# A change to a kernel

A Trainium2 kernel in raw Bass. Each change is traced through the code before it is run; then its result is given, and at the end why.

## The inputs

From the reference program:

~~~python
kernel_name = 'mk_macaron_d4_jaxref_r8_d9d932'
~~~

The reference program's inputs, by name, type and shape:

~~~text
L0_attn_x: float32 [4, 512, 128]
L0_attn_qkv_w: float32 [384, 128]
L0_attn_qkv_b: float32 [384]
L0_attn_proj_w: float32 [128, 128]
L0_attn_proj_b: float32 [128]
L0_attn_rel_pos_emb: float32 [255, 128]
L0_ffn_gate_w: float32 [8, 128]
L0_ffn_w1: float32 [8, 128, 512]
L0_ffn_b1: float32 [8, 512]
L0_ffn_w2: float32 [8, 512, 128]
L0_ffn_b2: float32 [8, 128]
L1_attn_Wq1: float32 [64, 128]
L1_attn_Wk1: float32 [64, 128]
L1_attn_Wq2: float32 [128, 128]
L1_attn_Wk2: float32 [128, 128]
L1_attn_Wv: float32 [128, 128]
L1_attn_Wo: float32 [128, 128]
L1_attn_bo: float32 [128]
L1_ffn_gate_weight: float32 [8, 128]
L1_ffn_w_gate: float32 [8, 64, 128]
L1_ffn_w_up: float32 [8, 64, 128]
L1_ffn_w_down: float32 [8, 128, 64]
L1_ffn_ws_gate: float32 [128, 128]
L1_ffn_ws_up: float32 [128, 128]
L1_ffn_ws_down: float32 [128, 128]
L2_attn_W_in: float32 [128, 256]
L2_attn_b_in: float32 [256]
L2_attn_W_out: float32 [128, 128]
L2_attn_b_out: float32 [128]
L2_ffn_w_gate: float32 [8, 128]
L2_ffn_w_in: float32 [8, 512, 128]
L2_ffn_w_out: float32 [8, 128, 512]
L3_attn_ln_gamma: float32 [128]
L3_attn_ln_beta: float32 [128]
L3_attn_W_qkv: float32 [384, 128]
L3_attn_b_qkv: float32 [384]
L3_attn_W_out: float32 [128, 128]
L3_attn_b_out: float32 [128]
L3_ffn_wg: float32 [128, 8]
L3_ffn_w1: float32 [8, 128, 512]
L3_ffn_b1: float32 [8, 512]
L3_ffn_w2: float32 [8, 512, 128]
L3_ffn_b2: float32 [8, 128]
~~~

## The kernel

This version passes the check below. Parts that the changes do not touch are left out, as marked.

~~~python
from contextlib import ExitStack
import concourse.bass as bass
from concourse import mybir
from concourse.bass import IndirectOffsetOnAxis
F32 = mybir.dt.float32
BF16 = mybir.dt.bfloat16
F16 = mybir.dt.float16
U32 = mybir.dt.uint32
ALU = mybir.AluOpType
ACT = mybir.ActivationFunctionType
AX = mybir.AxisListType.X
P = 128
B, T, D = 4, 512, 128
TOKENS = B * T
TILES = TOKENS // P
GROUP = T // P
E = 8
HID = 512
CH = HID // P
HEADS, HD = 16, 8
EPS = 1e-5
CAP0 = -(-5 * TOKENS // (4 * E))
CAP3 = 2 * -(-TOKENS // E)
OUT_OF_BOUNDS = 1.0e6
MASKED = -1.0e30
F16_LEAST = -65504.0
def semaphores(g, name):
    def sem(n):
        g.spent.append((name, g.nc.alloc_semaphore(f"{name}_{n}")))
        return g.spent[-1][1]
    return sem
def clear_semaphores(g, kept=()):
# ... lines 33 to 38 stand in the diff
        self.rstd, self.xn = sem("ln_rstd"), sem("ln_rows")
        self.xnt_psum, self.xnt = sem("ln_rows_transposed"), sem("ln_columns")
        self.twice = twice
        self.gate = gate
        if gate is not None:
            self.logits_psum, self.logits = sem("ln_logits_psum"), sem("ln_logits")
        if twice:
            self.inner_var, self.affine = sem("ln_inner_var"), sem("ln_affine")
def ln_stats(g, v, s, b, src=None):
    ln_tile_stats(g, v, s, b, src)
    ln_moments(g, v, s, b)
def ln_tile_stats(g, v, s, b, src=None):
    src = g.x if src is None else src
    for i in range(GROUP * b, GROUP * (b + 1)):
        g.nc.vector.bn_stats(g.stats[:, i, :], src[:, i, 0:D]).then_inc(s.stats, 1)
def ln_moments(g, v, s, b):
    nc = g.nc
    v.wait_ge(s.stats, GROUP * (b + 1))
    for i in range(GROUP * b, GROUP * (b + 1)):
        nc.vector.bn_aggr(g.moments[:, i, :], g.stats[:, i, :]).then_inc(s.moments, 1)
    v.wait_ge(s.moments, GROUP * (b + 1))
    nc.vector.tensor_scalar(g.var_eps[:, GROUP * b:GROUP * (b + 1)],
                            g.moments[:, GROUP * b:GROUP * (b + 1), 1],
                            EPS, None, ALU.add).then_inc(s.var_eps, 1)
def ln_rstd(g, pool, s, b):
    cols = slice(GROUP * b, GROUP * (b + 1))
    pool.wait_ge(s.var_eps, b + 1)
    g.nc.gpsimd.tensor_tensor(g.rstd[:, cols], g.var_eps[:, cols], g.neg_half[:, cols],
                              ALU.pow).then_inc(s.rstd, 1)
def ln_rows(g, v, s, b, src=None):
    src = g.x if src is None else src
    v.wait_ge(s.rstd, b + 1)
    for i in range(GROUP * b, GROUP * (b + 1)):
        g.nc.vector.tensor_scalar(g.xn[:, i, 0:D], src[:, i, 0:D], g.moments[:, i, 0:1],
                                  g.rstd[:, i:i + 1], ALU.subtract, ALU.mult).then_inc(s.xn, 1)
class TwofoldNorm:
    def __init__(self, g, sb, s):
# ... lines 76 to 88 left out
    def roots(self, pool, b):
# ... lines 90 to 92 left out
        g.nc.gpsimd.tensor_tensor(self.rstd[:, :, cols], self.var[:, :, cols],
                                  g.neg_half[:, None, cols].to_broadcast([P, 2, GROUP]), ALU.pow).then_inc(s.rstd, 1)
    def rows(self, v, b):
        g, nc, s, cols = self.g, self.g.nc, self.s, slice(GROUP * b, GROUP * (b + 1))
        v.wait_ge(s.rstd, b + 1)
        for i in range(GROUP * b, GROUP * (b + 1)):
            nc.vector.tensor_scalar(g.xn[:, i, 0:D], g.x[:, i, :], g.moments[:, i, 0:1], self.rstd[:, 1, i:i + 1],
                                    ALU.subtract, ALU.mult).then_inc(s.xn, 1)
# ... lines 101 to 103 left out
    def residual(self, act, b):
        g, s = self.g, self.s
        act.wait_ge(s.xn, GROUP * (b + 1))
# ... lines 107 to 110 left out
def ln_transpose(g, pe, s, b, bank, one_bank=False):
    pe.wait_ge(s.xn, GROUP * (b + 1))
    if one_bank and b >= 1:
        pe.wait_ge(s.xnt if s.gate is None else s.logits, b)
    for j in range(GROUP):
        mm = g.nc.tensor.transpose(bank[:, j * P:(j + 1) * P], g.xn[:, GROUP * b + j, 0:D], g.ident[:])
# ... lines 117 to 151 left out
def write_untaken(g, queue, mixtures):
    for n in mixtures:
        rows = g.dispatched[n]
        queue.dma_start(rows.rearrange("(p j) d -> p j d", p=P),
                        g.untaken[:, None, :].to_broadcast([P, rows.shape[0] // P, D + 1])).then_inc(g.untaken_written[n], 16)
def zero_returned(g, queue, half):
    rows = g.returned[half * TOKENS:(half + 1) * TOKENS, :]
    queue.dma_start(rows.rearrange("(p j) d -> p j d", p=P),
                    g.untaken[:, None, 0:D].to_broadcast([P, TILES, D])).then_inc(g.returned_zeroed, 16)
def setup(g, beside):
    nc = g.nc
    with ExitStack() as ctx:
        sem = semaphores(g, "setup")
# ... lines 165 to 189 left out
        def _(act):
# ... lines 191 to 194 left out
            nc.scalar.copy(g.xn[:, :, D], g.token[:, 0:TILES])
# ... lines 196 to 212 left out
        def _(pool):
# ... lines 214 to 225 left out
            after(nc.gpsimd.tensor_copy(g.identb[:], g.ident[:]))
# ... lines 227 to 233 left out
            for part, unit in enumerate((RelativeBias.UNIT, 1.0)):
                for half in range(2):
                    rows = slice(HALF * half, HALF * half + HALF)
                    after(nc.gpsimd.affine_select(out=beside.flips[rows, part], in_=beside.flips[rows, part], compare_op=ALU.not_equal,
                                                  fill=unit, base=1 - P, pattern=[[HALF, 2], [1, P]], channel_multiplier=1))
            after(nc.gpsimd.memset(g.expert_selector[:], 0.0))
            chunks = g.expert_selector[:].rearrange("p c (h r) -> p c h r", h=2)
            for part in range(PARTS):
                after(nc.gpsimd.affine_select(out=chunks, in_=chunks, compare_op=ALU.not_equal, fill=1.0,
                                              base=-part * E, pattern=[[-2, E // 2], [-1, 2], [0, P // 2]], channel_multiplier=1))
            after(nc.gpsimd.memset(g.mask_kq[:], 0.0))
            after(nc.gpsimd.affine_select(out=g.mask_kq[:], in_=g.mask_kq[:], compare_op=ALU.is_ge, fill=MASKED,
                                          base=0, pattern=[[1, P]], channel_multiplier=-1))
            after(nc.gpsimd.memset(g.mask_qk[:], 0.0))
            after(nc.gpsimd.affine_select(out=g.mask_qk[:], in_=g.mask_qk[:], compare_op=ALU.is_ge, fill=MASKED,
                                          base=0, pattern=[[-1, P]], channel_multiplier=1))
def first_max(g, after, scores, best, work, onehot):
    for step in range(5):
        after(first_max_step(g, step, scores, best, work, onehot, g.tie[:]))
def first_max_step(g, step, scores, best, work, onehot, tie):
    v, tiles = g.nc.vector, scores.shape[1]
    wide = [P, tiles, E]
    if step == 0:
        return v.tensor_reduce(best, scores, axis=AX, op=ALU.max)
    if step == 1:
        return v.tensor_tensor(work, scores, best[:, :, None].to_broadcast(wide), ALU.is_equal)
    if step == 2:
        return v.tensor_tensor(work, work, g.rev[:, 0:tiles, :], ALU.mult)
    if step == 3:
        return v.tensor_reduce(tie, work, axis=AX, op=ALU.max)
    return v.tensor_tensor(onehot, work, tie[:, :, None].to_broadcast(wide), ALU.is_equal)
class Routing:
    CHOOSE, PLACE = 5, 7
    def __init__(self, g, ctx, name, n, choices, cap):
        sem = semaphores(g, name)
        sb = lambda n, shape, dt=F32: ctx.enter_context(g.nc.sbuf_tensor(f"{name}_{n}", shape, dt))
        self.g, self.choices, self.cap = g, choices, cap
        self.slots, self.dispatched, self.untaken_written = E * cap, g.dispatched[n], g.untaken_written[n]
        self.step, self.chosen, self.counted, self.taken, self.slots_ready, self.scattered = (sem(n) for n in (
            "routing_step", "chosen", "ranks_counted", "ranks_taken", "slots", "scattered"))
        self.steps = 0
        picks = choices * TILES
        self.best, self.tie = sb("best", [P, choices, TILES]), sb("expert_from_last", [P, choices, TILES])
# ... lines 277 to 282 stand in the diff
        self.steps += 1
        ins.then_inc(self.step, 1)
    def own_last(self, v):
        if self.steps:
            v.wait_ge(self.step, self.steps)
    def choose_step(self, v, step, c, b):
        g = self.g
        group = slice(GROUP * b, GROUP * (b + 1))
        self.own_last(v)
        if step == 0 and c == 1:
            v.wait_ge(self.chosen, self.choices * b + 1)
            self.mark(g.nc.vector.scalar_tensor_tensor(self.rest[:], self.hot[:, 0, group, :], MASKED, g.logits[:, group, :],
                                                       ALU.mult, ALU.add))
            self.own_last(v)
        ins = first_max_step(g, step, g.logits[:, group, :] if c == 0 else self.rest[:], self.best[:, c, group], self.work[:],
                             self.hot[:, c, group, :], self.tie[:, c, group])
        if step == self.CHOOSE - 1:
            ins.then_inc(self.chosen, 1)
        else:
            self.mark(ins)
    def choose(self, v, c, b):
        for step in range(self.CHOOSE):
            self.choose_step(v, step, c, b)
    def count(self, pe, b, bank):
        g, nc = self.g, self.g.nc
        pe.wait_ge(self.chosen, self.choices * b + 1)
        group = slice(GROUP * b, GROUP * (b + 1))
        nc.tensor.matmul(bank[:, 0:GROUP * E], g.beforeb[:], self.hot[:, 0, group, :].rearrange("p k e -> p (k e)"),
                         start=True, stop=False)
        for k in range(GROUP * (b + 1) - 1):
            t = max(0, k + 1 - GROUP * b)
            mm = nc.tensor.matmul(bank[:, t * E:GROUP * E], g.onesb[:],
                                  self.hot[:, 0, k:k + 1, :].to_broadcast([P, GROUP - t, E]),
                                  start=False, stop=k == GROUP * (b + 1) - 2)
        mm.then_inc(self.counted, 1)
    def count_second(self, pe, bank):
        g, nc = self.g, self.g.nc
        for k in range(TILES):
            if k % GROUP == 0:
                pe.wait_ge(self.chosen, 2 * (k // GROUP) + 1)
            nc.tensor.matmul(bank[:, 0:TILES * E], g.onesb[:], self.hot[:, 0, k:k + 1, :].to_broadcast([P, TILES, E]),
                             start=k == 0, stop=False)
        pe.wait_ge(self.chosen, 2 * B)
        nc.tensor.matmul(bank[:, 0:TILES * E], g.beforeb[:], self.hot[:, 1, :, :].rearrange("p k e -> p (k e)"),
                         start=False, stop=False)
        for k in range(TILES - 1):
            mm = nc.tensor.matmul(bank[:, (k + 1) * E:TILES * E], g.onesb[:],
                                  self.hot[:, 1, k:k + 1, :].to_broadcast([P, TILES - 1 - k, E]),
                                  start=False, stop=k == TILES - 2)
        mm.then_inc(self.counted, 1)
    def place_step(self, v, step, c, first, tiles, bank):
        ops = self.g.nc.vector
        nth = (first + tiles) // GROUP + c
        mine, here = slice(c * TILES + first, c * TILES + first + tiles), slice(first, first + tiles)
        self.own_last(v)
        if step == 0:
            self.mark(ops.tensor_scalar(self.base[:, mine], self.tie[:, c, here], -float(self.cap),
                                        float(self.slots) - OUT_OF_BOUNDS, ALU.mult, ALU.add))
        elif step == 1:
            v.wait_ge(self.chosen, self.choices * ((first + tiles) // GROUP - 1) + c + 1)
            v.wait_ge(self.counted, nth)
            ops.tensor_tensor(self.product[:, 0:tiles, :], bank[:, 0:tiles * E].rearrange("p (k e) -> p k e", e=E),
                              self.hot[:, c, here, :], ALU.mult).then_inc(self.taken, 1)
        elif step == 2:
            v.wait_ge(self.taken, nth)
            self.mark(ops.tensor_reduce(self.rank[:, mine], self.product[:, 0:tiles, :], axis=AX, op=ALU.add))
        elif step == 3:
            self.mark(ops.tensor_scalar(self.keep[:, mine], self.rank[:, mine], float(self.cap), None, ALU.is_lt))
        elif step == 4:
            self.mark(ops.tensor_tensor(self.slot[:, mine], self.base[:, mine], self.rank[:, mine], ALU.add))
        elif step == 5:
            self.mark(ops.tensor_tensor(self.slot[:, mine], self.slot[:, mine], self.keep[:, mine], ALU.mult))
        else:
            ops.tensor_scalar(self.scatter_i[:, mine], self.slot[:, mine], OUT_OF_BOUNDS, None, ALU.add
                              ).then_inc(self.slots_ready, 1)
# ... lines 358 to 369 stand in the diff
                in_=rows[:, k, :], in_offset=None,
                bounds_check=self.slots - 1, oob_is_err=False).then_inc(self.scattered, 16)
def moe_capacity(g, name, routing, routed, w1, b1, w2, b2, last=False, twice=False, gate=None, beside=None, prefetch=None,
                 products=None, follow=None):
    nc = g.nc
    choices, cap, dispatched = routing.choices, routing.cap, routing.dispatched
    full, rest = cap // P, cap % P
    sizes = [P] * full + [rest] * (rest > 0)
    nt = len(sizes)
    picks = choices * TILES
    tile_loads = 1 + (rest > 0)
    with ExitStack() as ctx:
        sem = semaphores(g, name)
        sb = lambda n, shape, dt=F32: ctx.enter_context(nc.sbuf_tensor(f"{name}_{n}", shape, dt))
        ln = None if last else LayerNormSems(sem, twice, gate)
        small_loaded = sem("biases_loaded")
        w_loaded = [sem("w_loaded0"), sem("w_loaded1")]
        d_loaded = [sem("slots_loaded0"), sem("slots_loaded1")]
        route, exp_in, exp_out = sem("route"), sem("exp_in"), sem("exp_out")
        dt_psum, dt_ready = sem("slots_transposed"), sem("slot_columns")
# ... lines 390 to 395 stand in the diff
        xn2 = sb("second_rows", [P, TILES, D + 1]) if choices == 2 else None
        b1_sb = sb("b1", [P, E * CH])
        b2_sb = sb("b2", [P, E, D])
        w1_sb = [sb(f"w1_{i}", [P, HID]) for i in range(2)]
        w2_sb = [sb(f"w2_{i}", [P, CH, D]) for i in range(2)]
        d_sb = [sb(f"slots_{i}", [P, nt, D + 1]) for i in range(2)]
        dt_sb = [sb(f"slot_columns_{i}", [P, cap]) for i in range(2)]
        h_sb = [sb(f"hidden_{i}", [P, CH, cap]) for i in range(2)]
        o_sb = [sb(f"out_{i}", [P, nt, D]) for i in range(2)]
        slot_token = [sb(f"slot_tokens_{i}", [P, nt], U32) for i in range(2)]
        logits = g.logits
        best, keep = routing.best, routing.keep
        expd = sb("expd", [P, TILES, E])
        gates = sb("gates", [P, choices, TILES])
        denom = sb("denom", [P, TILES])
        weight = sb("weight", [P, picks])
        back = sb("back", [P, picks, D])
        twofold = TwofoldNorm(g, sb, ln) if twice else None
        xnt_bank = [g.bank[0], g.bank[1]]
        rank_bank = g.bank[2:7]
        to_route = range(routed, B)
        h_bank = g.bank[2:6]
        o_bank = g.bank[6:8]
        last_bank = [g.bank[7], g.bank[6], g.bank[0], g.bank[1]]
        block = ctx.enter_context(nc.Block(no_gpsimd_drain=True))
        @block.sync
        def _(sp):
            if prefetch:
                prefetch.load(sp)
            sp.dma_start(b1_sb[:], b1).then_inc(small_loaded, 16)
            sp.dma_start(b2_sb[:], b2.rearrange("e d -> (e d)").partition_broadcast(P)).then_inc(small_loaded, 16)
            def load_weights(e, i):
                sp.dma_start(w1_sb[i][:], w1[bass.ds(e * P, P), :]).then_inc(w_loaded[i], 16)
                sp.dma_start(w2_sb[i][:], w2[bass.ds(e * HID, HID), :].rearrange("(c p) d -> p c d", p=P)
                             ).then_inc(w_loaded[i], 16)
            def load_slots(e, i):
                sp.dma_start(d_sb[i][:, 0:full, :],
                             dispatched[bass.ds(e * cap, full * P), :].rearrange("(t p) d -> p t d", p=P)
# ... lines 434 to 439 left out
            sp.wait_ge(routing.scattered, 16 * picks)
# ... lines 441 to 449 left out
            for i in range(2):
                sp.wait_ge(stored[i], 16 * nt * (E // 2))
            for b in range(B):
                for c in range(choices):
# ... lines 454 to 457 left out
            if follow:
                follow.first_operands(sp)
            if last:
                for b in range(B):
                    sp.wait_ge(added, choices * GROUP * (b + 1))
                    sp.dma_start(g.out[b * T:(b + 1) * T, :].rearrange("(i p) d -> p i d", p=P),
                                 g.x[:, GROUP * b:GROUP * (b + 1), :]).then_inc(x_stored, 16)
                sp.wait_ge(x_stored, 16 * B)
        @block.tensor
        def _(pe):
            for b in to_route:
                routing.count(pe, b, rank_bank[b])
            if choices == 2:
                routing.count_second(pe, rank_bank[B])
            pe.wait_ge(routing.taken, B + choices - 1)
            def turn_slots(e, i, nth):
                pe.wait_ge(d_loaded[i], 16 * tile_loads * nth)
                for t, n in enumerate(sizes):
                    mm = nc.tensor.transpose(xnt_bank[i][:, t * P:t * P + n], d_sb[i][0:n, t, 0:D], g.ident[0:n, 0:n])
                mm.then_inc(dt_psum, 1)
            def hidden(e, i, nth):
                pe.wait_ge(dt_ready, e + 1)
                pe.wait_ge(w_loaded[i], 32 * nth)
                for c in range(CH):
                    nc.tensor.matmul(h_bank[c][:, 0:cap], w1_sb[i][:, c * P:(c + 1) * P], dt_sb[i][:],
                                     start=True, stop=True).then_inc(h_psum, 1)
            def output(e, i):
                for c in range(CH):
                    pe.wait_ge(h_ready, CH * e + c + 1)
                    for t, n in enumerate(sizes):
                        mm = nc.tensor.matmul(o_bank[i][0:n, t * D:(t + 1) * D],
                                              h_sb[i][:, c, t * P:t * P + n], w2_sb[i][:, c, :],
                                              start=(c == 0 and t == 0), stop=(c == CH - 1), skip_group_check=True)
                mm.then_inc(o_psum, 1)
            def last_output(e, i):
                pe.wait_ge(h_ready, CH * (e + 1))
                for t, n in enumerate(sizes):
                    if t == 1:
                        pe.wait_ge(o_ready, e + 2)
                    for c in range(CH):
                        mm = nc.tensor.matmul(last_bank[t][0:n, 0:D],
# ... lines 499 to 504 stand in the diff
                    hidden(2 * k + i, i, k + 1)
                    turn_slots(2 * k + i + 1, 1 - i, k + 1 + i)
                    pe.wait_ge(o_ready, 2 * k + i + 1)
                    output(2 * k + i, i)
            for e in (E - 2, E - 1):
                hidden(e, e % 2, E // 2)
                if e == E - 2:
                    turn_slots(E - 1, 1, E // 2)
                pe.wait_ge(o_ready, e + 1)
                (output if e == E - 2 else last_output)(e, e % 2)
            if products:
                pe.wait_ge(dt_ready, E)
# ... lines 517 to 526 stand in the diff
        def _(act):
            if beside:
                beside.load_tiles(act)
            if products:
                products.load(act)
            if choices == 2:
                nc.scalar.copy(xn2[:, :, 0:D], g.xn[:, :, 0:D])
                nc.scalar.copy(xn2[:, :, D], g.token[:, TILES:2 * TILES]).then_inc(numbered, 1)
            act.wait_ge(exp_in, 1)
            nc.scalar.activation(expd[:] if choices == 1 else expd[:, :, 0], expd[:] if choices == 1 else expd[:, :, 0],
                                 ACT.Exp).then_inc(exp_out, 1)
            act.wait_ge(small_loaded, 32)
            def copy_columns(e, i):
                act.wait_ge(dt_psum, e + 1)
                nc.scalar.copy(dt_sb[i][:], xnt_bank[i][:, 0:cap]).then_inc(dt_ready, 1)
            def hidden(e, i):
                for c in range(CH):
                    act.wait_ge(h_psum, CH * e + c + 1)
                    nc.scalar.activation(h_sb[i][:, c, :], h_bank[c][:, 0:cap], ACT.Relu,
                                         bias=b1_sb[:, bass.ds(e * CH + c, 1)]).then_inc(h_ready, 1)
            copy_columns(0, 0)
            with act.Fori(0, E // 2 - 1) as k:
                for i in range(2):
                    hidden(2 * k + i, i)
                    copy_columns(2 * k + i + 1, 1 - i)
            hidden(E - 2, 0)
            copy_columns(E - 1, 1)
            hidden(E - 1, 1)
            if products:
                products.copy(act, xnt_bank)
            if beside:
                act.wait_ge(beside.tiled, 16 * 4 * (BIAS_PARTS + 1))
            if follow:
                for b in range(B):
                    ln_columns(g, act, ln, b, g.bank[2 + b])
                    if b == 0:
                        follow.take(act, o_bank)
                    if b == 1:
                        follow.middle(act)
                    if twice:
                        twofold.residual(act, b)
            elif not last:
                ln_columns_and_logits(g, act, ln, range(B), lambda b: g.bank[2 + b])
        @block.vector
        def _(v):
# ... lines 572 to 576 left out
            nc.vector.memset(g.spare[:], 0.0).then_inc(o_ready, 2)
            for b in to_route:
                routing.choose(v, 0, b)
                if choices == 2:
                    routing.choose(v, 1, b)
                routing.place(v, 0, GROUP * b, GROUP, rank_bank[b])
            if choices == 2:
                routing.place(v, 1, 0, TILES, rank_bank[B])
            if choices == 1:
                nc.vector.tensor_tensor(expd[:], logits[:], best[:, 0, :, None].to_broadcast([P, TILES, E]),
# ... lines 587 to 598 left out
            if follow:
                follow.scale_bias(v)
            v.wait_ge(small_loaded, 32)
            for e in range(E):
                i, nth = e % 2, e // 2 + 1
                if e >= 2:
                    v.wait_ge(stored[i], 16 * nt * (nth - 1))
                v.wait_ge(d_loaded[i], 16 * tile_loads * nth)
                if rest:
                    nc.vector.tensor_copy(slot_token[i][0:rest, full:nt], d_sb[i][0:rest, full:nt, D])
                nc.vector.tensor_copy(slot_token[i][:, 0:full], d_sb[i][:, 0:full, D]).then_inc(numbers_ready, 1)
                if e == E - 1:
                    for t, m in enumerate(sizes):
                        v.wait_ge(o_psum, e + t + 1)
                        nc.vector.tensor_tensor(o_sb[i][0:m, t, :], last_bank[t][0:m, 0:D], b2_sb[0:m, e, :],
                                                ALU.add).then_inc(o_ready, 1)
                    continue
                v.wait_ge(o_psum, e + 1)
                if rest:
                    nc.vector.tensor_tensor(o_sb[i][0:rest, full, :], o_bank[i][0:rest, full * D:(full + 1) * D],
                                            b2_sb[0:rest, e, :], ALU.add)
                nc.vector.tensor_tensor(o_sb[i][:, 0:full, :], o_bank[i][:, 0:full * D].rearrange("p (t d) -> p t d", d=D),
                                        b2_sb[:, e:e + 1, :].to_broadcast([P, full, D]), ALU.add).then_inc(o_ready, 1)
            def add_rows(b):
                v.wait_ge(returned[b], 16 * choices)
                for c in range(choices):
                    if c:
                        v.wait_ge(added, (choices * b + c) * GROUP)
                    for j in range(GROUP * b, GROUP * (b + 1)):
                        k = c * TILES + j
                        nc.vector.scalar_tensor_tensor(g.x[:, j, :], back[:, k, :], weight[:, k:k + 1],
                                                       g.x[:, j, :], ALU.mult, ALU.add).then_inc(added, 1)
            for b in range(B + 1):
                if b < B:
                    add_rows(b)
                    if not last:
                        v.wait_ge(added, choices * GROUP * (b + 1))
                        if twice:
                            twofold.stats(v, b)
                        else:
                            ln_stats(g, v, ln, b)
                if not last and 0 <= b - 1 < B:
                    if twice:
                        twofold.rows(v, b - 1)
                    else:
                        ln_rows(g, v, ln, b - 1)
# ... lines 645 to 654 stand in the diff
                    pool.wait_ge(o_ready, e + 3 + (t if e == E - 1 else 0))
                    nc.gpsimd.indirect_dma_start(
                        out=g.returned[0:choices * TOKENS, :],
                        out_offset=IndirectOffsetOnAxis(ap=slot_token[e % 2][0:m, t:t + 1], axis=0),
                        in_=o_sb[e % 2][0:m, t, :], in_offset=None,
                        bounds_check=choices * TOKENS - 1, oob_is_err=False).then_inc(stored[e % 2], 16)
                if follow and e < E - 1:
                    follow.place(pool, e)
                if follow and e == E - 2:
                    follow.place(pool, E - 1)
            if not last:
                for b in range(B):
                    if twice:
                        twofold.roots(pool, b)
                    else:
                        ln_rstd(g, pool, ln, b)
                    if follow and b == 1:
                        follow.remainders(pool)
                    if follow and b == 2:
                        follow.low(pool)
def ffn1(g, name, gate=None, prefetch=None, fill=()):
    nc, a = g.nc, g.a
    routed, chunks = 4, 5
    wide = chunks * P
    with ExitStack() as ctx:
        sem = semaphores(g, name)
        sb = lambda n, shape, dt=F32: ctx.enter_context(nc.sbuf_tensor(f"{name}_{n}", shape, dt))
        ln = LayerNormSems(sem, gate=gate)
        loaded = sem("weights_loaded")
        scores_done, route = sem("scores_done"), sem("route")
        weights_ready, turned, columns_ready = sem("combine_ready"), sem("combine_turned"), sem("combine_columns")
        g_psum, u_psum, cb_psum, y_psum = sem("gate_psum"), sem("up_psum"), sem("combine_psum"), sem("y_psum")
        silu_done, gated, hidden, summed = sem("silu_done"), sem("gated"), sem("hidden"), sem("summed")
        xnt = g.xnt
        wg_sb, wu_sb = sb("wg", [P, wide]), sb("wu", [P, wide])
        wd_sb = sb("wd", [P, chunks, D])
        scores, others, work = (sb(n, [P, TILES, E]) for n in ("scores", "others", "work"))
# ... lines 692 to 716 left out
        def _(pe):
# ... lines 718 to 740 left out
            for i in range(TILES):
                if i == 8:
                    pe.wait_ge(columns_ready, 1)
                mm = nc.tensor.transpose(turn_bank[:].bitcast(BF16)[:, (i % 8) * P:(i % 8 + 1) * P],
                                         combine_parts[:, i, :], g.identb[:])
# ... lines 746 to 791 left out
        def _(v):
# ... lines 793 to 807 left out
            after(nc.vector.tensor_tensor(combine[:], work[:], denom[:, :, None].to_broadcast([P, TILES, E]), ALU.mult))
# ... lines 809 to 814 left out
            def add(b):
                v.wait_ge(y_psum, b + 1)
                rows = g.x[:, GROUP * b:GROUP * (b + 1), :].rearrange("p t d -> p (t d)")
                nc.vector.scalar_tensor_tensor(rows, y_bank[:], 0.5, rows, ALU.mult, ALU.add).then_inc(summed, 1)
# ... lines 819 to 851 left out
class ExpertProducts:
    def __init__(self, g, ctx, name, products):
        sem = semaphores(g, name)
# ... lines 855 to 859 left out
    def load(self, act):
        a = self.g.a
        for i in range(2):
            rows = slice(i * 4 * HID, (i + 1) * 4 * HID)
            for dst, src in ((self.w_in, a["l2_w_in"]), (self.w_out, a["l2_w_out"])):
                act.dma_start(dst[:, i, :, :], src[rows, :].rearrange("(c p) d -> p c d", p=P)).then_inc(self.loaded[i], 16)
# ... lines 866 to 877 left out
def ffn2(g, name, products, gate=None, prefetch=None):
    nc, a = g.nc, g.a
    with ExitStack() as ctx:
        sem = semaphores(g, name)
        sb = lambda n, shape, dt=F32: ctx.enter_context(nc.sbuf_tensor(f"{name}_{n}", shape, dt))
# ... lines 883 to 954 left out
        def _(v):
# ... lines 956 to 968 left out
            spread = lambda c: gates[:, c, :, None].to_broadcast([P, TILES, E])
# ... lines 970 to 973 left out
            sums, last = 0, {}
            def add_unit(turn, e, b):
                nonlocal sums
                for u in turn:
# ... lines 978 to 981 left out
                    if i in last:
                        v.wait_ge(partial, last[i])
# ... lines 984 to 987 left out
                    last[i] = sums
            def add_shares(b):
                v.wait_ge(summed, b + 1)
                v.wait_ge(partial, (b + 1) * (sum(len(turn) for turn in by_dve) * GROUP))
                tiles = slice(GROUP * b, GROUP * b + len(by_act))
                nc.vector.tensor_tensor(g.x[:, tiles, :], g.x[:, tiles, :], shares[:, b % 2, :, 0, :], ALU.add).then_inc(added, 1)
# ... lines 994 to 1016 left out
        sb = lambda n, shape: ctx.enter_context(g.nc.sbuf_tensor(f"rec2_{n}", shape, F32))
# ... lines 1018 to 1025 left out
def recurrence2(g, name, weights, gate):
    nc, a = g.nc, g.a
    with ExitStack() as ctx:
        sem = semaphores(g, name)
        sb = lambda n, shape, dt=F32: ctx.enter_context(nc.sbuf_tensor(f"{name}_{n}", shape, dt))
# ... lines 1031 to 1089 left out
        def _(v):
# ... lines 1091 to 1095 left out
            def add(b):
                v.wait_ge(y_psum, b + 1)
                rows = g.x[:, GROUP * b:GROUP * (b + 1), :]
                after(nc.vector.tensor_tensor(out[:].rearrange("p (t d) -> p t d", d=D),
                                              y_bank[b % 2][:].rearrange("p (t d) -> p t d", d=D),
                                              bout[:, None, :].to_broadcast([P, GROUP, D]), ALU.add))
                nc.vector.tensor_tensor(rows, rows, out[:].rearrange("p (t d) -> p t d", d=D), ALU.add).then_inc(added, 1)
# ... lines 1103 to 1135 left out
HALF = 64
# ... lines 1137 to 1145 left out
class RelativeBias:
# ... lines 1147 to 1151 left out
        sem = semaphores(g, name)
        sb = lambda n, shape, dt=F32: ctx.enter_context(g.nc.sbuf_tensor(f"{name}_{n}", shape, dt))
# ... lines 1154 to 1174 left out
    def sum_heads(self, v):
# ... lines 1176 to 1181 left out
        nc.vector.tensor_tensor(self.sums[:, 0:2, :], self.sums[:, 0:2, :],
                                self.sums[:, 2:3, :].to_broadcast([P, 2, HEADS]), ALU.subtract).then_inc(self.less_last, 1)
# ... lines 1184 to 1202 left out
    def load_tiles(self, act):
        act.wait_ge(self.stored, 16)
        lines = self.g.bias_lines.tensor
        for half in range(2):
            rows = slice(HALF * half, HALF * half + HALF)
            for chunk in range(2):
                at = half * self.L + HALF * chunk
                window = [[1, HALF], [2 * self.L, HEADS // 2], [1, 2 * P]]
                for n in range(BIAS_PARTS):
                    act.dma_start(self.kq[rows, :, chunk, n, :], bass.AP(lines, n * HEADS * self.L + at + 1, window)
                                  ).then_inc(self.tiled, 16)
                act.dma_start(self.qk[rows, :, chunk, :], bass.AP(lines, self.BACK * HEADS * self.L + at, window)
# ... lines 1215 to 1217 left out
        sb = lambda n, shape: ctx.enter_context(g.nc.sbuf_tensor(f"att{kind}_{n}", shape, F32))
# ... lines 1219 to 1237 left out
class AttentionStart:
    def __init__(self, g, ctx, name, weights):
        sem = semaphores(g, name)
        sb = lambda n, shape, dt=F32: ctx.enter_context(g.nc.sbuf_tensor(f"{name}_{n}", shape, dt))
# ... lines 1242 to 1275 left out
        for w, bank in zip((self.weights.wq, self.weights.wk), banks):
# ... lines 1277 to 1300 left out
    def write_side(self, sp, b, side, rows, done):
        dst = self.g.terms[b % 2][side]
        times = ((0, 0, 3), (3, 1, 2), (5, 2, 1)) if side == 0 else ((0, 0, 3), (3, 0, 2), (5, 0, 1))
        for at, part, n in times:
            if side == 0:
                src = self.parts[rows, 0, part:part + 1, :].to_broadcast([rows.stop - rows.start, n, T])
            else:
                src = self.parts[rows, 1, 0:n, :]
            sp.dma_start(dst[at:at + n, rows, :].rearrange("j r t -> r j t"), src).then_inc(done, 16)
# ... lines 1310 to 1325 left out
def attention(g, name, kind, weights, gate, bias=None, routing=None, begun=None):
# ... lines 1327 to 1345 left out
    with ExitStack() as ctx:
        sem = semaphores(g, name)
        sb = lambda n, shape, dt=F32: ctx.enter_context(nc.sbuf_tensor(f"{name}_{n}", shape, dt))
# ... lines 1349 to 1397 left out
        o_bank, misc_bank = g.bank[6], g.bank[7]
        block = ctx.enter_context(nc.Block(no_gpsimd_drain=True))
        def make_outer(engine, ops, G, side):
# ... lines 1401 to 1404 left out
            for t in range(GROUP):
# ... lines 1406 to 1410 left out
                ins = ops.tensor_tensor(outer[:, G % 2, side, t, :].rearrange("p (r s j) -> p r s j", r=R1, s=R2),
                                        one[:, :, None, :].to_broadcast(wide),
                                        two[:, None, :, :].to_broadcast(wide), ALU.mult)
            ins.then_inc(outer_ready[side], 1)
        @block.sync
        def _(sp):
# ... lines 1417 to 1449 left out
            def load_maxima(G):
                sp.wait_ge(max_turned, G + 1)
                i = G % RING
                for quarter in range(4):
                    queries = lambda rows: rows.rearrange("k p (t a c) -> k p t a c", t=GROUP, a=4)[:, :, :, quarter, :]
# ... lines 1455 to 1475 left out
        def _(pe):
            misc_last, other_last = [], []
            def bank_free(last, *reader):
                for s, value in last:
                    pe.wait_ge(s, value)
                last[:] = [reader]
# ... lines 1482 to 1501 left out
            def rows_bias(G, p, u):
                k, c0, pair = G * X + p * U + u, 0, PAIRS * (G % GROUPS) + p
                for t in row_units[u]:
                    w = keys_seen[t]
                    near = min(2 * P, w) if kind == 0 else P
                    dst = lambda r: g.psum[:, rows_bank(k) + r, c0 + w - near:c0 + w]
                    if kind == 0:
                        for chunk in range(2):
                            for r in range(2):
                                half, skip = slice(HALF * r, HALF * r + HALF), HALF * (chunk == 0 and near == 2 * P)
                                mm = nc.tensor.matmul(dst(r)[:, skip:near], flips[half, 0, chunk, :],
                                                      bias_qk[half, pair, chunk, 2 * P - near + skip:2 * P],
                                                      start=False, stop=chunk == 1, skip_group_check=True)
                    else:
                        for r in range(2):
                            mm = nc.tensor.matmul(dst(r), g.identb[:], g.mask_qk[:], start=False, stop=True,
# ... lines 1518 to 1540 left out
            def columns_bias(G, p, u):
                c0, pair = 0, PAIRS * (G % GROUPS) + p
                for s in units[u]:
                    w, last = min(2 * P, width[s]), s == units[u][-1]
                    for n in range(BIAS_PARTS):
                        for chunk in range(2):
                            for r in range(2):
                                half, end = slice(HALF * r, HALF * r + HALF), last and n == BIAS_PARTS - 1 and chunk == 1
# ... lines 1549 to 1555 left out
            def columns_mask(r, u):
                c0 = 0
                for s in units[u]:
                    mm = nc.tensor.matmul(g.psum[:, cols_bank + r, c0:c0 + P], g.identb[:], g.mask_kq[:],
# ... lines 1560 to 1562 left out
            def context_half(G, x):
# ... lines 1564 to 1570 left out
                for j in range(GH):
                    mm = nc.tensor.matmul(o_bank[VW * j:VW * (j + 1), 2 * P * half:2 * P * (half + 1)],
# ... lines 1573 to 1577 left out
            def context_step(G, s):
# ... lines 1579 to 1584 left out
                for j in range(GH):
                    mm = nc.tensor.matmul(o_bank[VW * j:VW * (j + 1), first_query[s]:T],
# ... lines 1587 to 1635 left out
            def turn_outer(G, side, bank, last):
                pe.wait_ge(outer_ready[side], G + 1)
                bank_free(last, outer_taken, 2 * G + side + 1)
# ... lines 1639 to 1641 left out
            def split_turn(n, b, q, turn):
                done = 0 <= b - 1 < B
                if turn == 0:
                    if q == 0 and 0 <= b - 2 < B - 1:
                        norm_logits(b - 2)
                    if q == 1 and routing and 0 <= b - 2 < B - 1:
                        bank_free(misc_last, routing.taken, b - 1)
                        routing.count(pe, b - 2, misc_bank)
# ... lines 1650 to 1666 left out
            def outer_turn(n, b, q, turn):
                done, early = 0 <= b - 1 < B, n + 5 < GROUPS
                if turn == 0:
                    if 0 <= n + 5 < NG:
                        turn_outer(n + 5, 0, misc_bank, misc_last)
                        if early:
                            turn_outer(n + 5, 1, o_bank, other_last)
# ... lines 1674 to 1722 left out
        def _(act):
# ... lines 1724 to 1732 left out
            def copy_context(G):
# ... lines 1734 to 1736 left out
                nc.scalar.copy(context_t[:], o_bank[:]).then_inc(o_copied, 1)
# ... lines 1738 to 1779 left out
            def outer_turn(n, b, q, turn):
                done, early = 0 <= b - 1 < B, n + 5 < GROUPS
                if turn == 0:
                    if 0 <= n + 5 < NG:
                        take_outer(n + 5, 0, misc_bank)
                        if early:
                            take_outer(n + 5, 1, o_bank)
# ... lines 1787 to 1822 left out
        def _(v):
# ... lines 1824 to 1855 left out
            def normalise(G):
# ... lines 1857 to 1863 left out
                nc.vector.tensor_tensor(dst, by_head[:, :, :, 0:HD], recip[:, :, :, None].to_broadcast([P, GROUP, GH, HD]),
# ... lines 1865 to 1872 left out
            def take_values(b):
# ... lines 1874 to 1878 left out
                nc.vector.tensor_tensor(values[:, b % 2, :, :, 0:HD],
                                        misc_bank[:].rearrange("p (t h d) -> p t h d", t=GROUP, h=HEADS),
                                        bv[:].rearrange("p (h d) -> p h d", d=HD)[:, None, :, :]
                                        .to_broadcast([P, GROUP, HEADS, HD]), ALU.add).then_inc(v_ready, 1)
# ... lines 1883 to 1886 left out
            def route_next(r, q, turn):
                if q == 0:
                    if turn == 1:
                        v.wait_ge(ln.logits, r + 1)
                    if 1 <= turn <= routing.CHOOSE:
                        routing.choose_step(v, turn - 1, 0, r)
                elif q == 1:
                    if 1 <= turn <= 4:
                        for step in ((0, 1), (2, 3), (4, 5), (6,))[turn - 1]:
                            routing.place_step(v, step, 0, GROUP * r, GROUP, misc_bank)
                elif q == 2 and routing.choices == 2:
                    if turn in (2, 4, 5):
                        for step in {2: (0, 1), 4: (2, 3), 5: (4,)}[turn]:
                            routing.choose_step(v, step, 1, r)
            def split_turn(n, b, q, turn):
                done = 0 <= b - 1 < B
                if routing and 0 <= b - 2 < B - 1:
# ... lines 1904 to 1955 left out
        def _(pool):
# ... lines 1957 to 1985 left out
            def add_bias(b):
                rows = g.x[:, GROUP * b:GROUP * (b + 1), :]
                if b == 0:
                    pool.wait_ge(loaded, weights.loads)
                nc.gpsimd.tensor_tensor(rows, rows, bo[:, None, :].to_broadcast([P, GROUP, D]), ALU.add).then_inc(biased, 1)
# ... lines 1991 to 1999 left out
            for n, b, q in slots():
# ... lines 2001 to 2003 left out
                if split:
                    if q == 2 and done:
                        ln_rstd(g, pool, ln, b - 1)
                    if routing and q == 3 and 0 <= b - 2 < B - 1:
                        routing.scatter(pool, 0, GROUP * (b - 2), GROUP, g.xn)
# ... lines 2009 to 2031 left out
class Shared:
    def __init__(self, nc, a, out):
        sb = lambda n, shape, dt=F32: nc.alloc_sbuf_tensor(n, shape, dt)
# ... lines 2035 to 2038 left out
        self.xn = sb("normalised_rows", [P, TILES, D + 1])
# ... lines 2040 to 2053 left out
        self.identb = sb("identb", [P, P], BF16)
# ... lines 2055 to 2062 left out
        self.bank = [self.psum[:, i, :] for i in range(8)]
# ... lines 2064 to 2066 left out
        self.dispatched = [nc.dram_tensor(f"dispatched{n}", (slots, D + 1), F32).ap()
# ... lines 2068 to 2071 left out
def program(nc, a, out, wanted=range(12)):
    g = Shared(nc, a, out)
    gate = [g.gates[:, layer, :] for layer in range(4)]
    route = lambda ctx, n, name, choices, cap: Routing(g, ctx, name, n, choices, cap)
    mixture = lambda name, layer, routing, routed, **more: moe_capacity(
        g, name, routing, routed, a[layer + "_w1"], a[layer + "_b1"], a[layer + "_w2"], a[layer + "_b2"], **more)
    with nc.sbuf_tensor("products2", [P, 2, 4 * D], F32) as products:
        with ExitStack() as routes:
            first, second = route(routes, 0, "route0_0", 1, CAP0), route(routes, 1, "route0_1", 1, CAP0)
            with ExitStack() as ctx:
# ... lines 2082 to 2086 left out
                with ExitStack() as beside:
                    bias = RelativeBias(g, beside, "bias", bias_kq, bias_qk, flips)
                    setup(g, bias)
                    mixture("moe0_0", "l0", first, 0, beside=bias, prefetch=weights, follow=begun)
                clear_semaphores(g, ("att0", "route0_1"))
                attention(g, "att0", 0, weights, gate[0], (bias_kq, bias_qk, flips), routing=second, begun=begun)
# ... lines 2093 to 2107 left out
    with ExitStack() as routes:
        first, second = route(routes, 2, "route3_0", 2, CAP3), route(routes, 3, "route3_1", 2, CAP3)
        with ExitStack() as ctx:
            weights = AttentionWeights(g, ctx, 3)
            begun = AttentionStart(g, ctx, "att3", weights)
            mixture("moe3_0", "l3", first, 0, twice=True, prefetch=weights, follow=begun)
            attention(g, "att3", 3, weights, gate[3], routing=second, begun=begun)
        mixture("moe3_1", "l3", second, B - 1, last=True)
# ... lines 2116 to 2165 left out
~~~

## The check

Each version is built for the chip and then run in the instruction-level simulator with its race detector on. The run must end, and the outputs must be finite and agree with the reference within bounds. A version can fail by a data race, a semaphore race, a deadlock, NaN or inf, wrong values, a read of memory that it has not written, or a refusal by the build. The simulator fills memory that was never written with NaN and refuses most reads of bytes that still belong to an earlier tile.

## Change 1, to the kernel above

~~~diff
--- before.py
+++ after.py
@@ -33,6 +33,9 @@
     g.nc.clear_and_free_semaphores([s for name, s in g.spent if name not in kept])
     g.nc.all_engine_barrier(sem_only=True)
     g.spent[:] = [(name, s) for name, s in g.spent if name in kept]
+def keep_clock(g, pe, bank, times):
+    for _ in range(times):
+        g.nc.tensor.matmul(bank[:], g.identb[:], g.identb[:, None, :].to_broadcast([P, GROUP, P]), start=True, stop=True)
 class LayerNormSems:
     def __init__(self, sem, twice=False, gate=None):
         self.stats, self.moments, self.var_eps = sem("ln_stats"), sem("ln_moments"), sem("ln_var_eps")
@@ -277,6 +280,7 @@
         self.hot = sb("onehot", [P, choices, TILES, E], BF16)
         self.work, self.rest = sb("route_work", [P, GROUP, E]), sb("rest_logits", [P, GROUP, E])
         self.product = sb("rank_products", [P, TILES, E])
+        self.spot = sb("spot", [P, 1])
         self.base, self.rank, self.keep = sb("base", [P, picks]), sb("rank", [P, picks]), sb("keep", [P, picks])
         self.slot, self.scatter_i = sb("slot", [P, picks]), sb("scatter_i", [P, picks], U32)
     def mark(self, ins):
@@ -358,12 +362,14 @@
     def place(self, v, c, first, tiles, bank):
         for step in range(self.PLACE):
             self.place_step(v, step, c, first, tiles, bank)
-    def scatter(self, pool, c, first, tiles, rows):
+    def scatter(self, pool, c, first, tiles, rows, near=None):
         if c == 0 and first == 0:
             pool.wait_ge(self.untaken_written, 16)
         pool.wait_ge(self.slots_ready, (first + tiles) // GROUP + c)
         for k in range(first, first + tiles):
             at = c * TILES + k
+            if near and k == first + tiles - GROUP:
+                self.g.nc.gpsimd.memset(self.spot[:], 0.0).then_inc(near, 1)
             self.g.nc.gpsimd.indirect_dma_start(
                 out=self.dispatched[0:self.slots, :],
                 out_offset=IndirectOffsetOnAxis(ap=self.scatter_i[:, at:at + 1], axis=0),
@@ -390,6 +396,7 @@
         h_psum, h_ready = sem("hidden_psum"), sem("hidden")
         o_psum, o_ready = sem("out_psum"), sem("out_rows")
         stored = [sem("stored0"), sem("stored1")]
+        near = sem("last_scatters_begun")
         numbered, numbers_ready, added = sem("rows_numbered"), sem("slot_tokens"), sem("added")
         x_stored = sem("x_stored") if last else None
         returned = [sem(f"rows_returned{b}") for b in range(B)]
@@ -499,6 +506,8 @@
                                               h_sb[i][:, c, t * P:t * P + n], w2_sb[i][:, c, :],
                                               start=(c == 0), stop=(c == CH - 1))
                     mm.then_inc(o_psum, 1)
+            pe.wait_ge(near, 1)
+            keep_clock(g, pe, o_bank[1], 20)
             turn_slots(0, 0, 1)
             with pe.Fori(0, E // 2 - 1) as k:
                 for i in range(2):
@@ -517,10 +526,19 @@
                 pe.wait_ge(o_ready, E + 1 + nt)
                 products.multiply(pe, xnt_bank)
             if follow:
+                keep_clock(g, pe, g.bank[2], 54 if choices == 2 else 38)
+            if not last:
+                pe.wait_ge(returned[0], 16 * choices)
+                keep_clock(g, pe, g.bank[2], 14)
+            if follow:
                 ln_transpose(g, pe, ln, 0, g.bank[2])
                 follow.project(pe, ln, o_bank)
                 for b in range(1, B):
+                    if b >= 2:
+                        keep_clock(g, pe, g.bank[2 + b], 8)
                     ln_transpose(g, pe, ln, b, g.bank[2 + b])
+                pe.wait_ge(o_ready, E + 1 + nt)
+                keep_clock(g, pe, last_bank[2], 14)
             elif not last:
                 ln_transpose_and_logits(g, pe, ln, range(B), lambda b: g.bank[2 + b])
         @block.scalar
@@ -645,10 +663,10 @@
         @block.gpsimd
         def _(pool):
             for b in to_route:
-                routing.scatter(pool, 0, GROUP * b, GROUP, g.xn)
+                routing.scatter(pool, 0, GROUP * b, GROUP, g.xn, near if choices == 1 and b == B - 1 else None)
             if choices == 2:
                 pool.wait_ge(numbered, 1)
-                routing.scatter(pool, 1, 0, TILES, xn2)
+                routing.scatter(pool, 1, 0, TILES, xn2, near)
             pool.wait_ge(g.returned_zeroed, 16 * choices)
             for e in range(E):
                 for t, m in enumerate(sizes):
~~~

### Trace

1. The hunks in order.
- `keep_clock(g, pe, bank, times)` is new: bf16 matmuls of `g.identb` by `g.identb` broadcast to [128, 4, 128], written to a whole bank, each with `start=True, stop=True`.
- `Routing` gains `spot` [P, 1], F32.
- `scatter` gains `near`: one Pool memset of `spot`, incrementing `near` by 1, before the scatter at k = first + tiles - GROUP.
- `moe_capacity` gains the semaphore `near`.
- PE waits `near >= 1` and runs 20 matmuls into `o_bank[1]`, which is bank 7, before `turn_slots(0, 0, 1)`.
- After the last output: 54 or 38 matmuls into bank 2 if `follow`; a wait on `returned[0]` and 14 more into bank 2 if not `last`; 8 each into banks 4 and 5; then `o_ready >= E + 1 + nt` and 14 into `last_bank[2]`, bank 0.
- The Pool's calls pass `near` to one scatter call.

2. Is the new matmul legal? Both operands are bf16 in SBUF, 128 partitions, 512 moving columns. The output is `bank[:]`, from `self.psum[:, i, :]`; `ln_transpose` and `y_bank` use 512 F32 columns of such a bank. The Trainium skill's PSUM page allows one matmul up to 512 F32 columns in one bank. A 2-D output with a broadcast 3-D moving operand already stands in `count_second`: `bank[:, 0:TILES * E]` with `.to_broadcast([P, TILES, E])`. `identb` is written by `after(nc.gpsimd.tensor_copy(g.identb[:], g.ident[:]))` in `setup`, which runs before the first mixture. Its block's opening is left out, but it is the program stage before, and `count` already reads the sibling constants `beforeb` and `onesb` first in moe0_0.

3. Is `near` raised exactly once per mixture? With choices = 1, to_route is range(0, 4) or range(3, 4); both contain b = 3. Then first = 12, tiles = 4, so k = 12 equals 12 + 4 - 4: one memset, at the first scatter. With choices = 2, the call is first = 0, tiles = 16; k = 12 matches, once. The c = 0 calls there pass None. The attention's call passes no `near`. So 0 goes to 1, with Pool the only incrementer and PE the only waiter. In `last` with choices 2 the second call still runs. No mixture is left without an increment.

4. Can the wait on `near` lock? PE reaches it after `pe.wait_ge(routing.taken, B + choices - 1)`, so every `count` has been issued and completed. Pool needs `slots_ready`, which the vector engine raises from steps that need only `counted` and its own results; with choices 2 it needs `numbered` from ACT, whose two copies need nothing from PE. Besides, `turn_slots(0, 0, 1)` needs `d_loaded`, and SP has `sp.wait_ge(routing.scattered, 16 * picks)`, which needs all the scatters that follow the memset on Pool. The new wait is implied by the old one. No cycle.

5. Does `spot` race or get read unwritten? It is written by one memset per Routing and read by nothing. Each Routing goes to one mixture. Growth is 4 bytes per partition before padding, for two Routings at a time; the total cannot be formed from the printed lines.

6. Bank 7, first use. Rank banks are banks 2 to 6, so DVE's `place` does not touch 7. DVE's first read of bank 7 is for e = 1 behind `v.wait_ge(o_psum, 2)`. PE writes output(1, 1) into bank 7 after the 20 matmuls. Bits: `keep_clock` sets the written-bits of all columns. Output then begins with `start=(c == 0 and t == 0)`; tile 0 has n = 128, so the bits of the whole bank and all four quadrants are cleared. Tiles 1 and 2 (cap = 320: 128, 128, 64; cap = 512: four of 128) overwrite on c = 0, then add. The sums are unharmed.

7. Bank 2 after the last output. Its previous reader is ACT, with `hidden(E - 1, 1)` reading `h_bank[0]`, raising `h_ready` on completion. PE in `last_output` does `pe.wait_ge(h_ready, CH * (e + 1))` = 32 with e = 7, the total. So ACT has finished banks 2 to 5. While the 54 or 38 matmuls run, DVE may be reading banks 7, 6, 0, 1 as `last_bank`; no shared bank. Products, where present, use `xnt_bank`, banks 0 and 1; also apart from bank 2.

8. The wait on `returned[0]`. DVE waits the same value, `v.wait_ge(returned[b], 16 * choices)`, in `add_rows`. The incrementing lines 454 to 457 are left out, but the value must be reached for DVE to go on. Might it depend on PE's later work? `ln_transpose(b=0)` waits `s.xn >= 4`, and DVE raises that only through `add_rows(0)`, so PE already stood behind `returned[0]`. The same holds for `ln_transpose_and_logits`, whose body is left out but which transposes the same rows. No new edge in the graph. A wait at the full count on a semaphore dedicated to b = 0 meets only its own DMAs.

9. Bank 2 again, before `ln_transpose(0)`: both writers are PE, in order, as that page states for matmuls. ACT's `ln_columns` on bank 2 follows the transpose's increment. Could ACT read the clock matmuls' data instead? For that it would have to pass without the transpose's semaphore; `keep_clock` increments nothing, so no count moves.

10. Banks 4 and 5, b = 2 and 3. No reader has used them since `h_ready` reached 32; ACT's next read is `ln_columns(g, act, ln, b, g.bank[2 + b])`, after the transpose into that bank. At b = 2 ACT may be on bank 3, a different bank. `follow.take(act, o_bank)` concerns banks 6 and 7. `follow.middle(act)` takes no bank; its body is left out.

11. Bank 0 at the end. DVE read it as `last_bank[2]` for t = 2. `o_ready` starts at 2 by the memset, gains 1 for each e from 0 to 6 (9), then nt: 12 for nt = 3, 13 for nt = 4. The wait E + 1 + nt = 12 or 13 is the total, so every such read has ended. ACT's last read of bank 0 is `copy_columns(6, 0)`, seen by PE in `hidden(6)` through `dt_ready >= 7`. `products.copy` would read bank 0, but the printed mixtures with `follow`, moe0_0 and moe3_0, pass no products. The next phase's first reads of bank 0 come after this Block.

12. Semaphores: one more per mixture. The new name goes through `sem`, so it enters `g.spent` and is cleared with the others. moe3_0 holds 33 by count, with `near`, moe3_1 about 25, two Routings 12; the attention's own are partly left out, with room likely remaining.

13. Weighing: the waits added are all implied by waits already there or by counts that DVE also needs, and each bank written has had its readers awaited. The riskiest access is the write to bank 0 by the last `keep_clock`, closed by `pe.wait_ge(o_ready, E + 1 + nt)`. What is left is unseen code in `follow` and the semaphore budget. The forecast is that the version passes.

Verdict before the run: it passes the check (chance of passing: 90 in 100).

### Result

The version passed the check. It also gave the right result on a Trainium2 chip.

## Why change 1 passed

A near version failed with a semaphore race:

~~~text
SemaphoreRace: PE (I-500) waits for semaphore $110 route0_0_scattered >= 224, which can be met by Pool (I-1190) (incremented it to 16), Pool (I-1193) (incremented it to 32), Pool (I-1196) (incremented it to 48), Pool (I-1199) (incremented it to 64), Pool (I-1203) (incremented it to 80), Pool (I-1206) (incremented it to 96), Pool (I-1209) (incremented it to 112), Pool (I-1212) (incremented it to 128), Pool (I-1216) (incremented it to 144), Pool (I-1219) (incremented it to 160), Pool (I-1222) (incremented it to 176), Pool (I-1225) (incremented it to 192), Pool (I-1229) (incremented it to 208), Pool (I-1232) (incremented it to 224) and also by Pool (I-1196) (incremented it to 48), Pool (I-1199) [cut]
~~~

From that version to this one (the hunks that bear on the fault; one other is left out):

~~~diff
--- before.py
+++ after.py
@@ -362,5 +363,5 @@
         for step in range(self.PLACE):
             self.place_step(v, step, c, first, tiles, bank)
-    def scatter(self, pool, c, first, tiles, rows):
+    def scatter(self, pool, c, first, tiles, rows, near=None):
         if c == 0 and first == 0:
             pool.wait_ge(self.untaken_written, 16)
@@ -368,4 +369,6 @@
         for k in range(first, first + tiles):
             at = c * TILES + k
+            if near and k == first + tiles - GROUP:
+                self.g.nc.gpsimd.memset(self.spot[:], 0.0).then_inc(near, 1)
             self.g.nc.gpsimd.indirect_dma_start(
                 out=self.dispatched[0:self.slots, :],
@@ -394,4 +397,5 @@
         o_psum, o_ready = sem("out_psum"), sem("out_rows")
         stored = [sem("stored0"), sem("stored1")]
+        near = sem("last_scatters_begun")
         numbered, numbers_ready, added = sem("rows_numbered"), sem("slot_tokens"), sem("added")
         x_stored = sem("x_stored") if last else None
@@ -503,6 +507,6 @@
                                               start=(c == 0), stop=(c == CH - 1))
                     mm.then_inc(o_psum, 1)
-            pe.wait_ge(routing.scattered, 16 * (picks - 2))
-            keep_clock(g, pe, o_bank[1], 16)
+            pe.wait_ge(near, 1)
+            keep_clock(g, pe, o_bank[1], 20)
             turn_slots(0, 0, 1)
             with pe.Fori(0, E // 2 - 1) as k:
@@ -660,8 +664,8 @@
         def _(pool):
             for b in to_route:
-                routing.scatter(pool, 0, GROUP * b, GROUP, g.xn)
+                routing.scatter(pool, 0, GROUP * b, GROUP, g.xn, near if choices == 1 and b == B - 1 else None)
             if choices == 2:
                 pool.wait_ge(numbered, 1)
-                routing.scatter(pool, 1, 0, TILES, xn2)
+                routing.scatter(pool, 1, 0, TILES, xn2, near)
             pool.wait_ge(g.returned_zeroed, 16 * choices)
             for e in range(E):
~~~

The easiest place to break is how PE learns that the last scatters are near, so that its 20 filler matmuls start about then. In the near version PE ran `pe.wait_ge(routing.scattered, 16 * (picks - 2))`: for 16 picks that is 224, 14 of 16 scatters. Pool issues these indirect DMAs without waiting for an earlier one to land, and all add to one semaphore. The message says 224 can be met by the increments that end at 224 "and also by" others; the printed list is cut there. The skill page on DMA gives the rule: when DMAs in flight share a semaphore, a partial count does not tell which of them have landed.

The passing version waits `pe.wait_ge(near, 1)`. Its only incrementer is one Pool memset of `self.spot`, guarded by `near and k == first + tiles - GROUP`, which holds at k = 12 in the one call per mixture that is given `near`, so only one increment can meet it. SP's `sp.wait_ge(routing.scattered, 16 * picks)` demands the full count, which every scatter must supply.

The memset says only that Pool got that far, but PE reads no scattered row on its strength: `turn_slots` waits on `d_loaded`. The matmuls write bank 7, free by then, and `output` later clears its written-bits. No chip run of the near version is shown.

The trace in hindsight. The forecast was right. Step 3 decided it: k = 12 once in each mixture, 0 to 1, one incrementer and one waiter; steps 6, 7 and 11 closed the banks. Recounted: `o_ready` ends at 2 + 7 + 3 = 12 or 2 + 7 + 4 = 13, as waited; `h_ready` ends at 32; moe3_0 holds 33 semaphores and moe3_1 holds 25. The trace did not contrast `near` with a partial wait on `scattered`, the fault of the near version. Step 4's order from `scattered` to the slot loads, step 8's increments of `returned`, step 10's body of `follow.middle` and step 12's attention semaphores rested on left-out lines; the pass settles those doubts for the simulator, and the chip's right result agrees.

To carry over. When an engine is to start at a point part-way through a run of DMAs that share one semaphore, and the later increments are ordered neither after its wait nor after the increments that the wait counts, check that it waits on a single increment of a semaphore of its own, not on a partial count of the shared one.
